# A change to a kernel

A Trainium2 kernel in raw Bass. Each change is traced through the code before it is run; then its result is given, and at the end why.

## The inputs

From the reference program:

~~~python
kernel_name = 'mk_flamingo_gated_d2_seqx_r2_d0c4ad'
~~~

The reference program's inputs, by name, type and shape:

~~~text
x: float32 [4, 1024, 1024]
ctx_2048: float32 [4, 1024, 1024]
g_xattn: float32 [2]
g_ffn: float32 [2]
L0_ffn_weight: float32 [1024, 1024]
L0_ffn_norm_weight: float32 [1024]
L1_ffn_router_w: float32 [1024, 8]
L1_ffn_Wa: float32 [8, 1024, 128]
L1_ffn_Wb: float32 [8, 128, 1024]
~~~

## The kernel

This version passes the check below. Parts that the changes do not touch are left out, as marked.

~~~python
from contextlib import ExitStack
import concourse.bass as bass
from concourse import mybir
P = 128
B, S, D = 4, 1024, 1024
TILES = B * S // P
PER_BATCH = S // P
KB = D // P
HALF = 512
E, RANK = 8, 128
HEAD_ROWS = 128
FP8_MAX, ACT_EPS, W_EPS = 448.0, 1e-4, 1e-6
LN_EPS, RMS_EPS = 1e-5, 1e-6
QP, SCALE_EPS = 127.0, 1e-5
NORM_EPS = 1e-12
AMP = 256.0
W_AMP = 2.0 ** 15
PROB_AMP = 1024.0
HID_SHRINK = 2.0 ** -12
ROUND_INT = 1.5 * 2.0 ** 23
ROUND_FP8 = 1.5 * 2.0 ** 20
# ... lines 22 to 28 stand in the diff
ACT = mybir.ActivationFunctionType
AX = mybir.AxisListType
# ... lines 31 to 42 stand in the diff
        self.sem, self.per = sem, per
    def at(self, tile, k=None, shift=0):
        return tile * self.per + (self.per * shift + (self.per if k is None else k))
# ... lines 46 to 51 stand in the diff
    def rows(t, tile):
        return t[ds(tile * P, P), :]
    with ExitStack() as stack:
        def sb(name, shape, dt=F32):
            return stack.enter_context(nc.sbuf_tensor(name, shape, dt))
        def signal(name, per=1):
            return Signal(stack.enter_context(nc.semaphore(name)), per)
        def signals(name, n, per=1):
            return [signal(f"{name}{i}", per) for i in range(n)]
        tern = sb("tern", [P, KB, D], F16)
        wa_hi, wa_lo = sb("wa_hi", [P, KB, D], F16), sb("wa_lo", [P, KB, D], F16)
        wb_hi, wb_lo = sb("wb_hi", [P, E, D], F16), sb("wb_lo", [P, E, D], F16)
        probs = sb("probs", [P, 2 * KB * D], F16)
        arena = [probs[:, 0:KB * D], probs[:, KB * D:]] + [sb(f"arena{i}", [P, KB * D], F16) for i in range(2, 4)]
        slot = [sb(f"slot{i}", [P, D]) for i in range(14)]
        gamma_b = sb("gamma_b", [P, D])
        rw_hl = sb("rw_hl", [P, KB, 2 * E], F16)
        gate_in, gate = sb("gate_in", [P, 4]), sb("gate", [P, 4])
        neg_half, neg_one = sb("neg_half", [P, TILES]), sb("neg_one", [P, 1])
        half_pow = sb("half_pow", [P, TILES])
        head_tab = sb("head_tab", [P, TILES, 3])
        row_tab = sb("row_tab", [P, TILES, 2])
        row_ab = sb("row_ab", [P, TILES])
# ... lines 75 to 78 left out
        def small(n=1):
            used[0] += n
            return tiny[:, used[0] - n:used[0]]
# ... lines 82 to 84 left out
        XP = [a2[:, i] for i in range(4)] + [a3[:, i] for i in range(3)]
        XS = a3[:, 3]
        XSTEP, CSTEP = XS.bitcast(BF16)[:, 0:D], slot[3][:].bitcast(BF16)[:, 0:D]
        XC = [slot[i] for i in range(3)]
        SQ, GSQ = slot[4], slot[10]
        XQ = lo_hi(slot[5])
# ... lines 91 to 110 stand in the diff
        cjunk = slot[13][:, HALF + 2 * BK:HALF + 3 * BK]
        cam = slot[13][:, HALF + 3 * BK:HALF + 3 * BK + 2 * PER_BATCH].rearrange("p (b i) -> p b i", b=2)
        diag = slot[13][:, D - 2 * P:D].bitcast(F16).rearrange("p (b n) -> p b n", b=2)
        cham, crh, cbm, crb = small(PER_BATCH), small(PER_BATCH), small(), small()
        cmx, cown, crec, crk = small(), small(), small(), small(2)
        cdq, ct2, cdh, cdl = small(), small(), small(), small()
        ecol = small(B)
        wst, wfin = small(3 * KB), small(4)
        wsum, wmax = small(), small()
        wsc, winv, wam, winvs, wamp, wab, ocol, rcol = (
            small(), small(), small(3), small(3), small(3), small(),
            small(), small())
        ea, ec, ejunk, eab = (slot[6][:, i * TILES:(i + 1) * TILES] for i in range(4))
        esum = small(2)
        gmax, gone, gsc, ginv, gq, wgate, c2col = (small() for i in range(7))
        X2, KX, T3, T4 = (slot[0], slot[1], slot[2]), slot[3], slot[5], slot[6]
        Y = T3
        Q2, Q2T = lo_hi(slot[7])
        QHL = (lo_hi(slot[8]), lo_hi(slot[9]))
        K2, V2 = ([arena[2][:, (4 * i + 2 * par) * D:(4 * i + 2 * par + 2) * D] for par in range(2)] for i in range(2))
        P2, T42 = [slot[i][:].bitcast(F16) for i in (12, 13)], slot[10][:].bitcast(F16)
# ... lines 132 to 135 left out
        KHL, VHL = [halves(k) for k in K2], [halves(v) for v in V2]
        PH, PL = [halves(p)[0] for p in P2], [halves(p)[1] for p in P2]
# ... lines 138 to 156 left out
        def blocks(ap):
            return ap.rearrange("p (k n) -> p k n", k=ap.shape[1] // P)
        def spread(ap, n=P):
# ... lines 160 to 166 stand in the diff
        c_s = signal("c_s", 2)
        x_in, x_st, x_ra, x_rs, x_xc = (signals("x_in", 2, 16), signal("x_st", 3), signal("x_ra"), signal("x_rs"),
# ... lines 169 to 183 stand in the diff
                                           signal("l3_lo"))
        kx_in, k_hi, k_lo, k_turned = signal("kx_in", 16), signal("k_hi"), signal("k_lo"), signal("k_turned", 16)
        s_sc, s_mx, s_nb, s_exp, s_ri = (signal("s_sc", 8), signal("s_mx", 8), signal("s_nb", 8),
                                         signal("s_exp", 8), signal("s_ri", 16))
        s_ph, s_pl, s_pv, s_x3 = signal("s_ph", 8), signal("s_pl", 8), signal("s_pv", 2), signal("s_x3", 2)
# ... lines 189 to 197 left out
        def weight_tile(kind, r):
            if kind == 0:
                return w0[ds(r * P, P), :]
            if kind == 1:
# ... lines 202 to 227 stand in the diff
            sp.dma_start(rw_raw, router_w.rearrange("(k p) e -> p k e", p=P)).then_inc(rw_in.sem, 16)
            def load_x(n):
                after(sp, x_xc, n - 2)
                if n >= X_RING:
                    sp.wait_ge(x1_out.sem, x1_out.at(n - X_RING))
                    sp.wait_ge(e_sq.sem, e_sq.at(n - X_RING))
                sp.dma_start(XP[n % X_RING], rows(x_rows, n)).then_inc(x_in[n % 2].sem, 16)
# ... lines 235 to 250 stand in the diff
                after(sp, mm1, n - 2)
                for i in range(2):
                    sp.dma_start_transpose(blocks(XT[n % 2][i]), XHL[n % 2][i]).then_inc(x_turned[n % 2].sem, 16)
            def turn_w0(r):
                sp.wait_ge(w_tern.sem, w_tern.at(r))
                sp.dma_start_transpose(tern[:, :, r * P:(r + 1) * P], W0T).then_inc(w_turned.sem, 16)
# ... lines 257 to 279 stand in the diff
            sp.wait_ge(w_lo_set.sem, w_lo_set.at(KB - 1))
            sp.dma_start(KX[:], rows(c_rows, 0)).then_inc(kx_in.sem, 16)
            sp.wait_ge(go.sem, 1)
            def load_k(n):
                after(sp, k_lo, n - 1)
                sp.dma_start(KX[:], rows(c_rows, n)).then_inc(kx_in.sem, 16)
# ... lines 286 to 347 left out
            sp.wait_ge(o_out.sem, o_out.at(TILES - 1))
        @block.gpsimd
        def _(pool):
            pool.memset(ident, 0.0).then_inc(ids.sem, 1)
            pool.memset(neg_half[:], -0.5)
            pool.memset(ones, 1.0).then_inc(ids.sem, 1)
            for e in range(E):
# ... lines 355 to 381 stand in the diff
                if n >= 2:
                    pool.wait_ge(x_turned[n % 2].sem, x_turned[n % 2].at(n // 2 - 1))
                pool.tensor_tensor(blocks(XHL[n % 2][1]), blocks(XQ[n % 2]), spread(xdl[:, n % 4]), ALU.mult)\
                    .then_inc(x_lo.sem, 1)
            def x_round(n):
                pool.wait_ge(x_u.sem, x_u.at(n))
                after(pool, x_hi, n - 2)
                after(pool, x_lo, n - 2)
                pool.tensor_tensor(XQ[n % 2], XC[n % 3][:], XSTEP, ALU.subtract).then_inc(x_q.sem, 1)
            def c_round(m):
                if m >= PER_BATCH:
                    pool.wait_ge(c_s.sem, c_s.at(m))
                    pool.tensor_tensor(C[m % C_RING], C[m % C_RING], CSTEP, ALU.add).then_inc(c_u.sem, 1)
                pool.wait_ge(c_u.sem, c_u.at(m))
                after(pool, c_fill, m - 2)
                pool.tensor_tensor(CQ[m % 2], C[m % C_RING], CSTEP, ALU.subtract).then_inc(c_q.sem, 1)
            def c_tables(b):
                heads = slice(b * PER_BATCH, (b + 1) * PER_BATCH)
                pool.wait_ge(cf_d.sem, cf_d.at(b, 8))
                pool.tensor_scalar(head_tab[:, heads, 0], crh[:], AMP, 1.0, ALU.mult, ALU.mult).then_inc(cf_tab.sem, 1)
                pool.tensor_scalar(head_tab[:, heads, 1], cham[:], HEAD_ROWS ** -0.5 / (AMP * AMP), 1.0, ALU.mult,
# ... lines 403 to 410 stand in the diff
                pool.tensor_tensor(wab[:], wam[:, 0:1], wam[:, 1:2], ALU.mult).then_inc(wf_pool.sem, 1)
                pool.tensor_scalar(rcol[:], wam[:, 2:3], 1.0 / (AMP * AMP), 1.0, ALU.mult, ALU.mult).then_inc(wf_pool.sem, 1)
                pool.tensor_scalar(wgate[:], wsc[:], gate[:, 2:3], 1.0 / QP, ALU.mult, ALU.mult).then_inc(wf_pool.sem, 1)
# ... lines 414 to 442 stand in the diff
                pool.tensor_scalar(a[:], mv[:, 1:2], LN_EPS, 1.0 / (AMP * AMP), ALU.add, ALU.mult).then_inc(p.sem, 1)
                pool.wait_ge(p.sem, p.at(n, 1))
                pool.tensor_tensor(rs[:], a[:], neg_half[:, 0:1], ALU.pow).then_inc(p.sem, 1)
                pool.wait_ge(p.sem, p.at(n, 2))
                pool.tensor_scalar(nb[:], mv[:, 0:1], rs[:], -1.0, ALU.mult, ALU.mult).then_inc(p.sem, 1)
            def query_low(n):
                pool.wait_ge(l3_hi.sem, l3_hi.at(n))
                pool.tensor_tensor(QHL[n % 2][1], T3[:], QHL[n % 2][0], ALU.subtract).then_inc(l3_lo.sem, 1)
# ... lines 451 to 468 left out
            for n in range(-1, TILES + 1):
# ... lines 470 to 492 left out
                if prev:
                    hidden_low(n - 1, 1)
                if cur:
# ... lines 496 to 507 stand in the diff
                                       scale=factors[:, k:k + 1])
                a.then_inc(sig.sem, 1)
            def centre(n):
                i = n % 2
                act.wait_ge(x_in[i].sem, x_in[i].at(n // 2))
                act.wait_ge(x_st.sem, x_st.at(n))
                after(act, x_q, n - 3)
                act.activation(XC[n % 3][:], XP[n % X_RING], ACT.Identity, bias=xmv[:, i, 0:1], scale=-1.0)\
                   .then_inc(x_xc.sem, 1)
            def x_scale(n):
                act.wait_ge(x_k.sem, x_k.at(n))
# ... lines 519 to 525 stand in the diff
            def c_scale(m):
                b, i = divmod(m, PER_BATCH)
                if i == 0:
                    act.wait_ge(cf_k.sem, cf_k.at(b))
                act.activation(C[m % C_RING], C[m % C_RING], ACT.Identity, scale=crk[:, b % 2:b % 2 + 1])\
                   .then_inc(c_v.sem, 1)
            def c_evict(m):
# ... lines 533 to 536 left out
                for part, (grain, sig) in enumerate(((FILL_HI, c_hi), (FILL_LO, c_lo))):
                    act.activation(w_out[part][b % 2][:, :, :, i * CHUNK:(i + 1) * CHUNK], filled[:, part], ACT.Identity,
                                   scale=1.0 / grain).then_inc(sig.sem, 1)
            def x1_square(n):
                act.wait_ge(e_st.sem, e_st.at(n))
                after(act, e_max, n - 1)
# ... lines 543 to 571 stand in the diff
                act.activation(KHL[n % 2][0], KX[:], ACT.Identity, scale=head_tab[:, n, 0:1]).then_inc(k_hi.sem, 1)
            def exp(n, c):
                act.wait_ge(s_mx.sem, s_mx.at(n, c + 1))
                act.activation(nbias[c % 2][:], nmx[c % 2][:], ACT.Identity, scale=head_tab[:, n, 1:2]).then_inc(s_nb.sem, 1)
# ... lines 576 to 580 left out
                act.activation(PF[c % 2], sc[:, c % 2, :], ACT.Exp, bias=nbias[c % 2][:], scale=head_tab[:, n, 1:2],
                               accum_out=rsum[c % 2][:]).then_inc(s_exp.sem, 1)
# ... lines 583 to 611 left out
            for n in range(-1, TILES + 1):
# ... lines 613 to 648 left out
                if cur:
                    prob_high(n, 6)
                    exp(n, 7)
# ... lines 652 to 658 stand in the diff
                pe.transpose(c_spread, wide, ident).then_inc(cf_spread.sem, 1)
            def fill(m):
                b, i = divmod(m, PER_BATCH)
                pe.wait_ge(c_q.sem, c_q.at(m))
# ... lines 663 to 672 left out
            def product(j, ks):
                w = j // PER_BATCH % 2
                hi, lo = XT[j % 2]
                for k in ks:
                    cols = slice(k * P, (k + 1) * P)
# ... lines 678 to 684 left out
            for j in range(FIRST, TILES):
                if is_x(j):
                    if j % PER_BATCH == 0:
                        pe.wait_ge(c_lo.sem, c_lo.at(j + PER_BATCH - 1))
                    pe.wait_ge(x_turned[j % 2].sem, x_turned[j % 2].at(j // 2))
                    after(pe, e_x1, j - 2)
                    product(j, range(KB // 2))
                if j in TABLE_STEPS:
# ... lines 693 to 698 stand in the diff
                    pe.wait_ge(wf_dve.sem, 8)
                    pe.wait_ge(c_lo.sem, c_lo.at(TILES - 1))
                    pe.transpose(w_spread, wide[0:4, :], ident[0:4, 0:4]).then_inc(wf_pe.sem, 1)
                if is_x(j):
                    product(j, range(KB // 2, KB)).then_inc(mm1.sem, 1)
                if is_c(j + C_FILL):
                    if j + C_FILL == W_TURN_AFTER + 1:
                        pe.wait_ge(wf_dve.sem, 6)
# ... lines 707 to 712 left out
            def three_pass_half(a, h, l_hi, l_lo, r_hi, r_lo, ks=range(KB)):
                cols = slice(h * HALF, (h + 1) * HALF)
# ... lines 715 to 736 left out
            def values(n, h, ks):
# ... lines 738 to 746 left out
                for j in ks:
                    cols = slice(j * P, (j + 1) * P)
# ... lines 749 to 790 left out
            every, early, late = range(KB), range(KB // 2), range(KB // 2, KB)
# ... lines 792 to 826 left out
        def _(dve):
# ... lines 828 to 843 left out
            def x_round_start(n):
                after(dve, x_q, n - 1)
                round_step(XC[n % 3][:], XSTEP, x_v, x_s, n)
                round_add(XC[n % 3][:], XSTEP, x_s, x_u, n)
            def c_round_start(m):
                after(dve, c_q, m - 1)
                round_step(C[m % C_RING], CSTEP, c_v, c_s, m)
                if m < PER_BATCH:
                    round_add(C[m % C_RING], CSTEP, c_s, c_u, m)
# ... lines 853 to 880 stand in the diff
                i = b % 2
                dve.wait_ge(cf_spread.sem, cf_spread.at(b))
                after(dve, cf_tab, b - 1)
                dve.tensor_reduce(csafe.rearrange("p (n k) -> p n k", k=KB),
                                  c_spread.rearrange("p (n h k) -> p n k h", h=2, k=KB), AX.X, ALU.max).then_inc(cf_d.sem, 1)
# ... lines 886 to 916 left out
            def finish_x1(n):
# ... lines 918 to 921 left out
                dve.scalar_tensor_tensor(out=XP[n % X_RING], in0=sc[:, n % 2, :], scalar=ecol[:, b:b + 1], in1=XP[n % X_RING],
                                         op0=ALU.mult, op1=ALU.add, accum_out=esum[:, i:i + 1]).then_inc(e_x1.sem, 1)
                dve.wait_ge(e_x1.sem, e_x1.at(n))
                dve.tensor_scalar(row_tab[:, n, 0:1], esum[:, i:i + 1], -1.0 / D, None, ALU.mult).then_inc(e_st.sem, 1)
            def x1_max(n):
# ... lines 927 to 936 stand in the diff
                dve.tensor_reduce(wfin[:, 0:1], wst[:, 0:KB], AX.X, ALU.add).then_inc(wf_dve.sem, 1)
                dve.tensor_reduce(wfin[:, 1:2], wst[:, KB:2 * KB], AX.X, ALU.max).then_inc(wf_dve.sem, 1)
                dve.tensor_reduce(wfin[:, 2:3], wst[:, 2 * KB:3 * KB], AX.X, ALU.max).then_inc(wf_dve.sem, 1)
                dve.tensor_reduce(wfin[:, 3:4], rw_raw, AX.XY, ALU.max, apply_absolute_value=True)\
                   .then_inc(wf_dve.sem, 1)
            def weight_widest():
                dve.wait_ge(wf_pe.sem, 1)
                dve.tensor_reduce(wmax[0:4, :], w_turn, AX.X, ALU.max).then_inc(wf_dve.sem, 1)
# ... lines 945 to 949 left out
            def weight_factors():
# ... lines 951 to 953 left out
                dve.wait_ge(wf_dve.sem, 9)
                dve.reciprocal(winv[:], wsc[:])
                dve.reciprocal(winvs[:], wam[:]).then_inc(wf_dve.sem, 1)
            def router_split():
                dve.wait_ge(wf_pool.sem, 5)
                dve.tensor_scalar(rw_hl[:, :, 0:E], rw_raw, wamp[:, 2:3], None, ALU.mult).then_inc(wf_dve.sem, 1)
                dve.wait_ge(wf_dve.sem, 11)
                dve.scalar_tensor_tensor(out=rw_hl[:, :, E:2 * E], in0=rw_raw, scalar=wamp[:, 2:3],
# ... lines 962 to 980 stand in the diff
            c_factors(0)
            for j in range(FIRST, LAST + 1):
# ... lines 983 to 997 stand in the diff
                if is_c(j + C_ROUND):
# ... lines 999 to 1012 stand in the diff
                if j == PREP:
                    router_split()
# ... lines 1015 to 1021 stand in the diff
            dve.tensor_reduce(gone[0:1, :], g_turn, AX.X, ALU.max).then_inc(g_dve.sem, 1)
            dve.wait_ge(g_dve.sem, 2)
            dve.tensor_scalar(wide[0:1, :], ones[0:1, :], gone[0:1, :], None, ALU.mult).then_inc(g_dve.sem, 1)
            dve.wait_ge(g_pe.sem, 2)
            dve.tensor_scalar(gsc[:], g_spread, SCALE_EPS, None, ALU.max).then_inc(g_dve.sem, 1)
            dve.wait_ge(g_dve.sem, 4)
            dve.reciprocal(ginv[:], gsc[:]).then_inc(g_dve.sem, 1)
            dve.wait_ge(g_dve.sem, 5)
# ... lines 1030 to 1056 left out
            def key_low(n):
                dve.wait_ge(k_hi.sem, k_hi.at(n))
                hi, lo = KHL[n % 2]
# ... lines 1060 to 1068 left out
            def finish_x3(n, h):
                cols = slice(h * HALF, (h + 1) * HALF)
# ... lines 1071 to 1108 left out
            def weigh_hidden(n, h):
                cols = slice(h * HALF, (h + 1) * HALF)
# ... lines 1111 to 1116 left out
            def finish_x4(n, h):
                cols = slice(h * HALF, (h + 1) * HALF)
# ... lines 1119 to 1195 left out
~~~

## The check

Each version is built for the chip and then run in the instruction-level simulator with its race detector on. The run must end, and the outputs must be finite and agree with the reference within bounds. A version can fail by a data race, a semaphore race, a deadlock, NaN or inf, wrong values, a read of memory that it has not written, or a refusal by the build. The simulator fills memory that was never written with NaN and refuses most reads of bytes that still belong to an earlier tile. The race detector takes semaphore waits and drains, with what follows from them, as order. Queue order serves between TensorE's matmuls and transposes, except in the row-tile case below; on another engine it does not order a compute instruction's write after an earlier compute instruction's read, whatever the distance. It also counts as data races, when nothing orders them, two engines on one PSUM bank and 32-partition quadrant, reads included; two matmuls from different row tiles of one tiling mode into one bank and quadrant; and two Pool instructions in which different Q7 cores both read or both write the same 16 partitions, the cores being counted from each operand's start partition. A wait on an engine's compute instruction covers its earlier compute instructions. Most reads of SBUF or PSUM bytes last written under another tensor's name are refused, padding included.

## Change 1, to the kernel above

~~~diff
--- before.py
+++ after.py
@@ -22,7 +22,7 @@
 FP8_MIN_NORMAL = 2.0 ** -6
 EXP_MASK = 0x7F80
 SPLIT7 = 2.0 ** 17 + 1.0
-TINY = 1e-30
+TINY = 1e-17
 F32, F16, BF16 = mybir.dt.float32, mybir.dt.float16, mybir.dt.bfloat16
 U32, U16 = mybir.dt.uint32, mybir.dt.uint16
 ALU = mybir.AluOpType
@@ -31,12 +31,16 @@
 ds = bass.ds
 FIRST, LAST = -11, TILES + 1
 C_SCALE, C_ROUND, C_FILL, C_EVICT, C_MAX = 11, 10, 9, 8, 19
-STAT, PREP = 9, 24
+PREP = 24
 X_RING, C_RING = 7, 11
 GROUPS, GROUP_ROWS, CHUNK = 16, 64, 8
 TABLE_STEPS = tuple(PER_BATCH * b - 11 for b in range(1, B))
 C_BEFORE_TURN = {b: PER_BATCH * b - 11 + C_EVICT if b else -1 for b in range(B)}
 W_TURN_AFTER = PREP - 3 + C_EVICT
+STAT_STEPS = 21
+C_GROUPS = ((0, 4), (4, 4), (8, 3))
+C_PAIRS = {11: 2, 12: 0, 13: 2, 14: 0}
+X_EARLY, NORM_COLS = 2, 4
 FILL_HI, FILL_LO = 2.0 ** 6, 2.0 ** 14
 class Signal:
     def __init__(self, sem, per):
@@ -46,6 +50,7 @@
 def flamingo_two_layers(nc, x, ctx_in, g_xattn, g_ffn, w0, gamma, router_w, wa, wb, out):
     x_rows = x.rearrange("b s d -> (b s) d")
     c_rows = ctx_in.rearrange("b s d -> (b s) d")
+    c_columns = ctx_in.rearrange("b (s r) (k q) -> b k s r q", s=GROUPS, k=KB)
     c_sets = ctx_in.rearrange("b (s r) (k q) -> b r s k q", s=GROUPS, k=KB)
     o_rows = out.rearrange("b s d -> (b s) d")
     x1_rows = nc.dram_tensor("x1_scratch", (B * S, D), F32, kind="Internal").ap()
@@ -91,20 +96,27 @@
         XHL = [lo_hi(slot[6]), lo_hi(slot[7])]
         XT = [lo_hi(slot[8]), lo_hi(slot[9])]
         WST = [slot[11], slot[12]]
-        W0, WA_RAW, WB_RAW = slot[11], slot[12], slot[3]
+        RAW = [slot[11][:], slot[12][:], slot[3][:]]
         ident = slot[13][:, 0:P]
         rw_raw = slot[13][:, P:P + KB * E].rearrange("p (k e) -> p k e", k=KB)
         ones = slot[13][:, 256:256 + P]
         wide = slot[13][:, 384:HALF]
         W0T = slot[13][:, HALF:D].bitcast(F16)
+        PREP_LATE = ((4, 25), (5, 26), (6, 27))
         rings = [quarters(t[:].rearrange("p e n -> p (e n)").bitcast(F32)) for t in (tern, wb_hi, wb_lo)]
         C = [ring[:, i] for ring in rings for i in range(4)][:C_RING]
         CQ = lo_hi(rings[2][:, 3])
+        RAW_EARLY = [rings[1][:, 2], rings[1][:, 3], rings[2][:, 2]]
+        RAW_LATE = [XP[slot_x] for slot_x, _ in PREP_LATE]
+        def raw(kind, r):
+            if r % 2 == 0:
+                return RAW[kind]
+            return (RAW_EARLY if r < KB // 2 else RAW_LATE)[kind]
         w_hi = [wa_hi[:], arena[0][:].rearrange("p (k n) -> p k n", k=KB)]
         w_lo = [wa_lo[:], arena[1][:].rearrange("p (k n) -> p k n", k=KB)]
         xst, xmv, xa_, xrstd = small(12), sb("xmv", [P, 2, 2]), small(), small(2)
         xam, xsafe, xrec, xk = small(KB), sb("xsafe", [P, 2, KB]), small(KB), sb("xk", [P, 2, KB])
-        xd, xt1, xt2 = small(KB), small(KB), small(KB)
+        xt2, eps8, top8x = small(KB), small(KB), small(KB)
         xdh, xdl = (slot[13][:, 192 + i * 32:224 + i * 32].rearrange("p (a k) -> p a k", a=4) for i in range(2))
         BK = PER_BATCH * KB
         own_block, csafe = slot[13][:, HALF:HALF + BK], slot[13][:, HALF + BK:HALF + 2 * BK]
@@ -160,7 +172,7 @@
             return ap.unsqueeze(2).to_broadcast([P, ap.shape[1], n])
         const_in, ids, gates, rw_in = signal("const_in", 16), signal("ids"), signal("gates"), signal("rw_in", 16)
         gsq, blocked = signal("gsq"), signal("blocked")
-        c_in = signals("c_in", C_RING, 16 * CHUNK)
+        c0_in, c_in = signals("c0_in", len(C_GROUPS), 16 * KB), signals("c_in", C_RING, 16 * CHUNK)
         ca_max, cf_wide, cf_spread = signal("ca_max"), signal("cf_wide", 2), signal("cf_spread")
         cf_d, cf_k, cf_diag, cf_tab = signal("cf_d", 12), signal("cf_k"), signal("cf_diag", 2), signal("cf_tab", 4)
         c_v, c_u, c_q, c_fill, c_hi, c_lo = (signal(f"c_{n}") for n in ("v", "u", "q", "fill", "hi", "lo"))
@@ -169,15 +181,16 @@
                                         signal("x_xc"))
         x_am, x_k, x_v, x_s, x_u, x_q = (signal("x_am", 3), signal("x_k"), signal("x_v"), signal("x_s", 2), signal("x_u"),
                                          signal("x_q"))
-        x_d, x_hi, x_lo, x_turned = signal("x_d", 5), signal("x_hi"), signal("x_lo"), signals("x_turned", 2, 32)
+        x_d, x_hi, x_lo, x_turned = signal("x_d", 3), signal("x_hi"), signal("x_lo"), signals("x_turned", 2, 32)
         mm1, e_x1, x1_out, e_st, e_sq, e_max = (signal("mm1"), signal("e_x1"), signal("x1_out", 16), signal("e_st"),
                                                 signal("e_sq"), signal("e_max"))
         st_in, st_red = signals("st_in", 2, 16), signal("st_red")
         wf_dve, wf_pe, wf_pool = signal("wf_dve"), signal("wf_pe"), signal("wf_pool")
-        wp_in, w_n, w_clip, w_tern, w_turned = (signal("wp_in", 48), signal("w_n"), signal("w_clip"), signal("w_tern"),
+        wf_root = signal("wf_root")
+        wp_in, w_n, w_clip, w_tern, w_turned = (signals("wp_in", 2, 48), signal("w_n"), signal("w_clip"), signal("w_tern"),
                                                 signal("w_turned", 16))
         w_hi_set, w_lo_set = signal("w_hi_set", 2), signal("w_lo_set", 2)
-        g_pool, g_dve, g_pe, go = signal("g_pool"), signal("g_dve"), signal("g_pe"), signal("go")
+        g_pool, g_dve, g_pe, go = signal("g_pool", 3), signal("g_dve"), signal("g_pe"), signal("go")
         xa_in, s2_y, s2_qt, s2_mm, s2_x2 = (signals("xa_in", 3, 16), signal("s2_y", 3), signal("s2_qt", 16),
                                             signal("s2_mm"), signal("s2_x2"))
         l3_st, l3_p, l3_t, l3_hi, l3_lo = (signal("l3_st", 3), signal("l3_p", 3), signal("l3_t"), signal("l3_hi"),
@@ -202,26 +215,57 @@
                 return wa[:, ds(r * P, P), :].rearrange("e k r -> k e r")
             return wb[ds(r, 1), :, :].rearrange("e r n -> (e r) n")
         def weight_slot(t, kind):
-            return t[:].rearrange("p (e r) -> p e r", e=E) if kind == 1 else t[:]
+            return t.rearrange("p (e r) -> p e r", e=E) if kind == 1 else t
         def after(eng, sig, tile, k=None):
             if tile >= 0:
                 eng.wait_ge(sig.sem, sig.at(tile, k))
         def is_x(n):
             return 0 <= n < TILES
+        def maxima_of(j):
+            return [m for m in range(PER_BATCH, TILES)
+                    if j == (min(m - C_MAX + 1, -4) if m < 2 * PER_BATCH else m - C_MAX)]
+        def stats_of(j):
+            return [t for t in range(3 * KB) if t * STAT_STEPS // (3 * KB) == j]
         def is_c(m, start=0):
             return start <= m < TILES
         def load_c_rows(eng, m, r):
             b, i = divmod(m, PER_BATCH)
             ring = c_in[m % C_RING]
             eng.dma_start(C[m % C_RING][:, r * P:(r + 1) * P], c_sets[b, i * CHUNK + r]).then_inc(ring.sem, 16)
+        def load_c_columns(eng, m, count, k, sig):
+            b, i = divmod(m, PER_BATCH)
+            at = m % C_RING
+            ring = (tern, wb_hi, wb_lo)[at // 4][:].rearrange("p e n -> p (e n)").bitcast(F32)
+            dst = ring[k::KB, (at % 4) * D:(at % 4 + count) * D].rearrange("p (r q) -> p r q", q=P)
+            src = c_columns[b, k][:, i * CHUNK:(i + count) * CHUNK]
+            eng.dma_start(dst, src).then_inc(sig.sem, 16)
+        def c_loaded(eng, m):
+            for g, (first, count) in enumerate(C_GROUPS):
+                if first <= m < first + count:
+                    eng.wait_ge(c0_in[g].sem, c0_in[g].at(0))
+                    return
+            if C_PAIRS.get(m, 1) == 0:
+                m -= 1
+            earlier = [k for k in range(C_RING, m) if k % C_RING == m % C_RING and C_PAIRS.get(k, 1)]
+            eng.wait_ge(c_in[m % C_RING].sem, c_in[m % C_RING].at(len(earlier)))
         @block.sync
         def _(sp):
             def load_c(m):
-                after(sp, c_q, m - C_RING)
-                for r in range(CHUNK):
-                    load_c_rows(sp, m, r)
-            for m in range(0, PER_BATCH, 2):
-                load_c(m)
+                count = C_PAIRS.get(m, 1)
+                if count == 0:
+                    return
+                after(sp, c_q, m + count - 1 - C_RING)
+                if count == 2:
+                    for k in range(KB):
+                        load_c_columns(sp, m, count, k, c_in[m % C_RING])
+                else:
+                    for r in range(CHUNK):
+                        load_c_rows(sp, m, r)
+            for n in range(X_EARLY):
+                sp.dma_start(XP[n], rows(x_rows, n)).then_inc(x_in[n].sem, 16)
+            for g, (first, count) in enumerate(C_GROUPS):
+                for k in range(KB // 2):
+                    load_c_columns(sp, first, count, k, c0_in[g])
             sp.dma_start(gate_in[:, 0:2], g_xattn.partition_broadcast(P)).then_inc(const_in.sem, 16)
             sp.dma_start(gate_in[:, 2:4], g_ffn.partition_broadcast(P)).then_inc(const_in.sem, 16)
             sp.dma_start(gamma_b[:], gamma.partition_broadcast(P)).then_inc(const_in.sem, 16)
@@ -235,16 +279,20 @@
             def load_stat(t):
                 kind, r = divmod(t, KB)
                 after(sp, st_red, t - 2)
-                sp.dma_start(weight_slot(WST[t % 2], kind), weight_tile(kind, r)).then_inc(st_in[t % 2].sem, 16)
+                sp.dma_start(weight_slot(WST[t % 2][:], kind), weight_tile(kind, r)).then_inc(st_in[t % 2].sem, 16)
             def load_prep(r):
-                if r == 0:
+                if r < 2:
                     sp.wait_ge(st_red.sem, st_red.at(3 * KB - 1))
                     sp.wait_ge(c_q.sem, c_q.at(TILES - 1))
                 else:
-                    sp.wait_ge(w_lo_set.sem, w_lo_set.at(r - 1))
-                    sp.wait_ge(w_tern.sem, w_tern.at(r - 1))
-                for kind, t in enumerate((W0, WA_RAW, WB_RAW)):
-                    sp.dma_start(weight_slot(t, kind), weight_tile(kind, r)).then_inc(wp_in.sem, 16)
+                    sp.wait_ge(w_lo_set.sem, w_lo_set.at(r - 2))
+                    sp.wait_ge(w_tern.sem, w_tern.at(r - 2))
+                for kind in range(3):
+                    if r % 2 and r > KB // 2:
+                        tile = PREP_LATE[kind][1]
+                        sp.wait_ge(x1_out.sem, x1_out.at(tile))
+                        sp.wait_ge(e_sq.sem, e_sq.at(tile))
+                    sp.dma_start(weight_slot(raw(kind, r), kind), weight_tile(kind, r)).then_inc(wp_in[r % 2].sem, 16)
             def turn_x(n):
                 sp.wait_ge(x_hi.sem, x_hi.at(n))
                 sp.wait_ge(x_lo.sem, x_lo.at(n))
@@ -257,23 +305,25 @@
             def store_x1(n):
                 sp.wait_ge(e_x1.sem, e_x1.at(n))
                 sp.dma_start(rows(x1_rows, n), XP[n % X_RING]).then_inc(x1_out.sem, 16)
-            load_c(PER_BATCH)
+            for n in range(X_EARLY):
+                turn_x(n)
+            load_x(2)
+            load_x(3)
             for j in range(FIRST, LAST + 1):
-                if is_x(j + 5):
+                if is_x(j + 5) and j + 5 > 3:
                     load_x(j + 5)
-                if is_c(j + C_MAX + 1, PER_BATCH + 1):
+                if is_c(j + C_MAX + 1, C_RING):
                     load_c(j + C_MAX + 1)
-                if STAT - 1 <= j < STAT + 11:
-                    load_stat(2 * (j - STAT + 1))
-                    load_stat(2 * (j - STAT + 1) + 1)
-                if PREP - 1 <= j < PREP - 1 + KB:
-                    load_prep(j - PREP + 1)
-                if is_x(j + 1):
+                for t in stats_of(j + 1):
+                    load_stat(t)
+                if is_x(j + 1) and j + 1 >= X_EARLY:
                     turn_x(j + 1)
                 if PREP <= j < PREP + KB:
                     turn_w0(j - PREP)
                 if is_x(j - 1):
                     store_x1(j - 1)
+                if PREP - 2 <= j < PREP - 2 + KB:
+                    load_prep(j - PREP + 2)
             sp.wait_ge(x1_out.sem, x1_out.at(TILES - 1))
             for n in range(3):
                 sp.dma_start(X2[n][:], rows(x1_rows, n)).then_inc(xa_in[n].sem, 16)
@@ -355,27 +405,18 @@
                 pool.memset(experts[:, e:e + 1], float(e))
             pool.memset(neg_one[:], -1.0)
             pool.memset(half_pow[:], 0.5)
-            pool.wait_ge(ids.sem, 2)
+            pool.memset(eps8, ACT_EPS)
+            pool.memset(top8x, FP8_MAX).then_inc(ids.sem, 1)
+            pool.wait_ge(ids.sem, 3)
             pool.affine_select(out=ident, in_=ident, compare_op=ALU.not_equal, fill=1.0, base=0,
                                pattern=[[-1, P]], channel_multiplier=1).then_inc(ids.sem, 1)
-            pool.wait_ge(gates.sem, 1)
             def x_rstd(n):
                 i = n % 2
                 pool.wait_ge(x_st.sem, x_st.at(n))
+                after(pool, x_rs, n - 1)
                 pool.tensor_scalar(xa_[:], xmv[:, i, 1:2], LN_EPS, 1.0, ALU.add, ALU.mult).then_inc(x_ra.sem, 1)
                 pool.wait_ge(x_ra.sem, x_ra.at(n))
                 pool.tensor_tensor(xrstd[:, i:i + 1], xa_[:], neg_half[:, 0:1], ALU.pow).then_inc(x_rs.sem, 1)
-            def x_factors(n):
-                pool.wait_ge(x_am.sem, x_am.at(n, 2))
-                pool.tensor_scalar(xd[:], xsafe[:, n % 2], -AMP / FP8_MAX, 1.0, ALU.mult, ALU.mult).then_inc(x_d.sem, 1)
-                pool.wait_ge(x_d.sem, x_d.at(n, 1))
-                pool.tensor_scalar(xt1[:], xd[:], SPLIT7, 1.0, ALU.mult, ALU.mult).then_inc(x_d.sem, 1)
-                pool.wait_ge(x_d.sem, x_d.at(n, 2))
-                pool.tensor_tensor(xt2[:], xt1[:], xd[:], ALU.subtract).then_inc(x_d.sem, 1)
-                pool.wait_ge(x_d.sem, x_d.at(n, 3))
-                pool.tensor_tensor(xdh[:, n % 4], xt1[:], xt2[:], ALU.subtract).then_inc(x_d.sem, 1)
-                pool.wait_ge(x_d.sem, x_d.at(n, 4))
-                pool.tensor_tensor(xdl[:, n % 4], xd[:], xdh[:, n % 4], ALU.subtract).then_inc(x_d.sem, 1)
             def x_low(n):
                 pool.wait_ge(x_q.sem, x_q.at(n))
                 pool.wait_ge(x_d.sem, x_d.at(n))
@@ -403,8 +444,20 @@
                                    ALU.mult).then_inc(cf_tab.sem, 1)
                 pool.tensor_scalar(head_tab[:, heads, 2], cham[:], gate[:, 1:2], 1.0 / (AMP * PROB_AMP), ALU.mult,
                                    ALU.mult).then_inc(cf_tab.sem, 1)
-                pool.tensor_scalar(ecol[:, b:b + 1], cbm[:], gate[:, 0:1], 1.0 / (AMP * W_AMP), ALU.mult,
+                pool.tensor_scalar(ecol[:, b:b + 1], cbm[:], gate[:, 0:1], -1.0 / (FP8_MAX * W_AMP), ALU.mult,
                                    ALU.mult).then_inc(cf_tab.sem, 1)
+            def weight_roots():
+                pool.wait_ge(wf_dve.sem, 4)
+                pool.tensor_tensor(wfin[:, 1:3], wfin[:, 1:3], half_pow[:, 0:2], ALU.pow).then_inc(wf_root.sem, 1)
+            def row_norms(first, count):
+                cols = slice(first, first + count)
+                pool.wait_ge(e_sq.sem, e_sq.at(first + count - 1))
+                pool.tensor_scalar(ea[:, cols], row_tab[:, cols, 1], (1.0 + RMS_EPS) / D, RMS_EPS * LN_EPS, ALU.mult,
+                                   ALU.add).then_inc(g_pool.sem, 1)
+                pool.wait_ge(g_pool.sem, g_pool.at(first // NORM_COLS, 1))
+                pool.tensor_tensor(ec[:, cols], ea[:, cols], neg_half[:, cols], ALU.pow).then_inc(g_pool.sem, 1)
+                pool.wait_ge(e_max.sem, e_max.at(first + count - 1))
+                pool.tensor_tensor(eab[:, cols], row_ab[:, cols], half_pow[:, cols], ALU.pow).then_inc(g_pool.sem, 1)
             def weight_factors():
                 pool.wait_ge(wf_dve.sem, 10)
                 pool.tensor_scalar(wamp[:], winvs[:], AMP, 1.0, ALU.mult, ALU.mult).then_inc(wf_pool.sem, 1)
@@ -414,29 +467,31 @@
                 pool.wait_ge(wf_pool.sem, 2)
                 pool.tensor_scalar(ocol[:], wab[:], gate[:, 3:4], 1.0 / (AMP ** 3 * HID_SHRINK), ALU.mult,
                                    ALU.mult).then_inc(wf_pool.sem, 1)
+            for n in range(X_EARLY):
+                x_rstd(n)
+            for n in range(X_EARLY):
+                x_round(n)
+                x_low(n)
+            pool.wait_ge(gates.sem, 1)
             c_tables(0)
             for j in range(FIRST, LAST + 1):
-                if is_x(j + 1):
+                if is_x(j + 1) and j + 1 >= X_EARLY:
                     x_low(j + 1)
-                if is_x(j + 4):
+                if is_x(j + 4) and j + 4 >= X_EARLY:
                     x_rstd(j + 4)
-                if is_x(j + 3):
-                    x_factors(j + 3)
                 if j in TABLE_STEPS:
                     c_tables((j + 11) // PER_BATCH)
                 if j == PREP - 1:
                     weight_factors()
-                if is_x(j + 2):
+                if j == PREP - 3:
+                    weight_roots()
+                if is_x(j + 2) and j + 2 >= X_EARLY:
                     x_round(j + 2)
                 if is_c(j + C_ROUND):
                     c_round(j + C_ROUND)
-            pool.wait_ge(e_sq.sem, e_sq.at(TILES - 1))
-            pool.tensor_scalar(ea[:], row_tab[:, :, 1], (1.0 + RMS_EPS) / D, RMS_EPS * LN_EPS, ALU.mult,
-                               ALU.add).then_inc(g_pool.sem, 1)
-            pool.wait_ge(g_pool.sem, 1)
-            pool.tensor_tensor(ec[:], ea[:], neg_half[:], ALU.pow).then_inc(g_pool.sem, 1)
-            pool.wait_ge(e_max.sem, e_max.at(TILES - 1))
-            pool.tensor_tensor(eab[:], row_ab[:], half_pow[:], ALU.pow).then_inc(g_pool.sem, 1)
+                if PREP <= j < PREP + TILES // NORM_COLS - 1:
+                    row_norms((j - PREP) * NORM_COLS, NORM_COLS)
+            row_norms(TILES - NORM_COLS, NORM_COLS)
             pool.wait_ge(go.sem, 1)
             def ln_factors(n, st, p, mv, a, rs, nb):
                 pool.wait_ge(st.sem, st.at(n))
@@ -496,12 +551,9 @@
                     row_factor(n, 7)
         @block.scalar
         def _(act):
-            for m in range(1, PER_BATCH, 2):
-                for r in range(CHUNK):
-                    load_c_rows(act, m, r)
-            act.wait_ge(const_in.sem, 48)
-            act.activation(gate[:], gate_in[:], ACT.Tanh).then_inc(gates.sem, 1)
-            act.activation(GSQ[:], gamma_b[:], ACT.Square).then_inc(gsq.sem, 1)
+            for g, (first, count) in enumerate(C_GROUPS):
+                for k in range(KB // 2, KB):
+                    load_c_columns(act, first, count, k, c0_in[g])
             def by_block(dst, src, factors, sig):
                 for k in range(KB):
                     a = act.activation(dst[:, k * P:(k + 1) * P], src[:, k * P:(k + 1) * P], ACT.Identity,
@@ -519,7 +571,7 @@
                 by_block(XC[n % 3], XC[n % 3], xk[:, n % 2], x_v)
             def x_high(n):
                 act.wait_ge(x_q.sem, x_q.at(n))
-                act.wait_ge(x_d.sem, x_d.at(n, 4))
+                act.wait_ge(x_d.sem, x_d.at(n, 2))
                 if n >= 2:
                     act.wait_ge(x_turned[n % 2].sem, x_turned[n % 2].at(n // 2 - 1))
                 by_block(XHL[n % 2][0], XQ[n % 2], xdh[:, n % 4], x_hi)
@@ -543,29 +595,46 @@
                 act.activation(SQ[:], XP[n % X_RING], ACT.Square, bias=row_tab[:, n, 0:1],
                                accum_out=row_tab[:, n, 1:2]).then_inc(e_sq.sem, 1)
             def weight_high(r):
-                act.wait_ge(wp_in.sem, wp_in.at(r))
-                act.activation(W0[:], W0[:], ACT.Identity, scale=winv[:]).then_inc(w_n.sem, 1)
-                act.activation(wa_hi[:, r, :], WA_RAW[:], ACT.Identity, scale=wamp[:, 0:1]).then_inc(w_hi_set.sem, 1)
-                act.activation(wb_hi[:, r, :], WB_RAW[:], ACT.Identity, scale=wamp[:, 1:2]).then_inc(w_hi_set.sem, 1)
+                act.wait_ge(wp_in[r % 2].sem, wp_in[r % 2].at(r // 2))
+                if r >= KB // 2:
+                    act.wait_ge(w_lo_set.sem, w_lo_set.at(KB // 2 - 1))
+                act.activation(raw(0, r), raw(0, r), ACT.Identity, scale=winv[:]).then_inc(w_n.sem, 1)
+                act.activation(wa_hi[:, r, :], raw(1, r), ACT.Identity, scale=wamp[:, 0:1]).then_inc(w_hi_set.sem, 1)
+                act.activation(wb_hi[:, r, :], raw(2, r), ACT.Identity, scale=wamp[:, 1:2]).then_inc(w_hi_set.sem, 1)
+            def weight_stat(t):
+                act.wait_ge(st_in[t % 2].sem, st_in[t % 2].at(t // 2))
+                act.activation(WST[t % 2][:], WST[t % 2][:], ACT.Abs if t < KB else ACT.Square,
+                               accum_out=wst[:, t:t + 1]).then_inc(st_red.sem, 1)
+            for n in range(X_EARLY):
+                centre(n)
+            for n in range(X_EARLY):
+                x_scale(n)
+            for n in range(X_EARLY):
+                x_high(n)
+            act.wait_ge(const_in.sem, 48)
+            act.activation(gate[:], gate_in[:], ACT.Tanh).then_inc(gates.sem, 1)
+            act.activation(GSQ[:], gamma_b[:], ACT.Square).then_inc(gsq.sem, 1)
             for j in range(FIRST, LAST + 1):
                 if j == PREP:
                     act.wait_ge(wf_pool.sem, 5)
                     act.wait_ge(mm1.sem, mm1.at(PREP - 1))
                     act.wait_ge(c_q.sem, c_q.at(TILES - 1))
-                if is_x(j + 1):
+                if is_x(j + 1) and j + 1 >= X_EARLY:
                     x_high(j + 1)
                 if is_c(j + C_EVICT):
                     c_evict(j + C_EVICT)
-                if is_x(j + 3):
+                if is_x(j + 3) and j + 3 >= X_EARLY:
                     x_scale(j + 3)
-                if is_x(j + 4):
+                if is_x(j + 4) and j + 4 >= X_EARLY:
                     centre(j + 4)
                 if is_c(j + C_SCALE):
                     c_scale(j + C_SCALE)
+                if is_x(j - 1):
+                    x1_square(j - 1)
+                for t in stats_of(j):
+                    weight_stat(t)
                 if PREP <= j < PREP + KB:
                     weight_high(j - PREP)
-                if is_x(j - 1):
-                    x1_square(j - 1)
             act.wait_ge(go.sem, 1)
             def key_high(n):
                 act.wait_ge(kx_in.sem, kx_in.at(n))
@@ -652,7 +721,7 @@
                     prob_high(n, 7)
         @block.tensor
         def _(pe):
-            pe.wait_ge(ids.sem, 3)
+            pe.wait_ge(ids.sem, 4)
             def c_spread_max(b):
                 pe.wait_ge(cf_wide.sem, cf_wide.at(b))
                 after(pe, c_lo, C_BEFORE_TURN[b])
@@ -693,6 +762,7 @@
                     c_spread_max((j + 11) // PER_BATCH)
                 if j == PREP - 3:
                     pe.wait_ge(wf_dve.sem, 4)
+                    pe.wait_ge(wf_root.sem, 1)
                     pe.wait_ge(c_lo.sem, c_lo.at(W_TURN_AFTER))
                     pe.transpose(w_turn, wfin[:], ident).then_inc(wf_pe.sem, 1)
                 if j == PREP - 1:
@@ -853,28 +923,43 @@
             def x_stats(n):
                 i = n % 2
                 dve.wait_ge(x_in[i].sem, x_in[i].at(n // 2))
+                after(dve, x_st, n - 1)
                 row_stats(XP[n % X_RING], xst, xmv[:, i], x_st, n)
             def x_max(n):
                 i = n % 2
                 dve.wait_ge(x_xc.sem, x_xc.at(n))
+                after(dve, x_k, n - 1)
+                after(dve, x_d, n - 1)
                 dve.tensor_reduce(xam[:], blocks(XC[n % 3][:]), AX.X, ALU.max, apply_absolute_value=True)\
                    .then_inc(x_am.sem, 1)
                 dve.wait_ge(x_am.sem, x_am.at(n, 1))
                 dve.wait_ge(x_rs.sem, x_rs.at(n))
-                dve.tensor_scalar(xsafe[:, i], xam[:], xrstd[:, i:i + 1], ACT_EPS, ALU.mult, ALU.max).then_inc(x_am.sem, 1)
+                dve.scalar_tensor_tensor(out=xsafe[:, i], in0=xam[:], scalar=xrstd[:, i:i + 1], in1=eps8, op0=ALU.mult,
+                                         op1=ALU.max).then_inc(x_am.sem, 1)
                 dve.wait_ge(x_am.sem, x_am.at(n, 2))
                 dve.reciprocal(xrec[:], xsafe[:, i]).then_inc(x_am.sem, 1)
                 dve.wait_ge(x_am.sem, x_am.at(n, 3))
-                dve.tensor_scalar(xk[:, i], xrec[:], xrstd[:, i:i + 1], FP8_MAX, ALU.mult, ALU.mult).then_inc(x_k.sem, 1)
+                dve.scalar_tensor_tensor(out=xk[:, i], in0=xrec[:], scalar=xrstd[:, i:i + 1], in1=top8x, op0=ALU.mult,
+                                         op1=ALU.mult).then_inc(x_k.sem, 1)
+                x_factors(n)
+            def x_factors(n):
+                d, hi, lo = xsafe[:, n % 2], xdh[:, n % 4], xdl[:, n % 4]
+                dve.scalar_tensor_tensor(out=xt2[:], in0=d, scalar=SPLIT7, in1=d, op0=ALU.mult,
+                                         op1=ALU.subtract).then_inc(x_d.sem, 1)
+                dve.wait_ge(x_d.sem, x_d.at(n, 1))
+                dve.scalar_tensor_tensor(out=hi, in0=d, scalar=SPLIT7, in1=xt2[:], op0=ALU.mult,
+                                         op1=ALU.subtract).then_inc(x_d.sem, 1)
+                dve.wait_ge(x_d.sem, x_d.at(n, 2))
+                dve.tensor_tensor(lo, d, hi, ALU.subtract).then_inc(x_d.sem, 1)
             def c_max(m):
                 b, i = divmod(m, PER_BATCH)
-                dve.wait_ge(c_in[m % C_RING].sem, c_in[m % C_RING].at(m // C_RING))
+                c_loaded(dve, m)
                 dve.tensor_reduce(cam[:, b % 2, i:i + 1], C[m % C_RING], AX.X, ALU.max, apply_absolute_value=True)\
                    .then_inc(ca_max.sem, 1)
             def c_widest(b):
                 dve.wait_ge(ca_max.sem, ca_max.at(PER_BATCH * (b + 1) - 1))
                 dve.tensor_reduce(cmx[:], cam[:, b % 2, :], AX.X, ALU.max).then_inc(cf_wide.sem, 1)
-                dve.wait_ge(ids.sem, 3)
+                dve.wait_ge(ids.sem, 4)
                 dve.wait_ge(cf_wide.sem, cf_wide.at(b, 1))
                 dve.tensor_scalar(wide, ones, cmx[:], None, ALU.mult).then_inc(cf_wide.sem, 1)
             def c_factors(b):
@@ -927,10 +1012,6 @@
                 dve.wait_ge(e_sq.sem, e_sq.at(n))
                 dve.tensor_tensor_reduce(out=SQ[:], in0=SQ[:], in1=GSQ[:], scale=1.0, scalar=0.0, op0=ALU.mult,
                                          op1=ALU.max, accum_out=row_ab[:, n:n + 1]).then_inc(e_max.sem, 1)
-            def weight_stat(t):
-                dve.wait_ge(st_in[t % 2].sem, st_in[t % 2].at(t // 2))
-                dve.tensor_reduce(wst[:, t:t + 1], WST[t % 2][:], AX.X, ALU.add if t < KB else ALU.max,
-                                  apply_absolute_value=True).then_inc(st_red.sem, 1)
             def weight_sums():
                 dve.wait_ge(st_red.sem, st_red.at(3 * KB - 1))
                 dve.wait_ge(rw_in.sem, 16)
@@ -962,19 +1043,28 @@
                                          in1=rw_hl[:, :, 0:E], op0=ALU.mult, op1=ALU.subtract).then_inc(wf_dve.sem, 1)
             def ternary_round(r):
                 dve.wait_ge(w_n.sem, w_n.at(r))
-                dve.tensor_scalar(W0[:], W0[:], 1.0, -1.0, ALU.min, ALU.max).then_inc(w_clip.sem, 1)
+                w = raw(0, r)
+                dve.tensor_scalar(w, w, 1.0, -1.0, ALU.min, ALU.max).then_inc(w_clip.sem, 1)
                 dve.wait_ge(w_clip.sem, w_clip.at(r))
                 after(dve, w_turned, r - 1)
-                dve.tensor_scalar(W0T, W0[:], ROUND_INT, ROUND_INT, ALU.add, ALU.subtract).then_inc(w_tern.sem, 1)
+                dve.tensor_scalar(W0T, w, ROUND_INT, ROUND_INT, ALU.add, ALU.subtract).then_inc(w_tern.sem, 1)
             def weight_low(r):
                 dve.wait_ge(w_hi_set.sem, w_hi_set.at(r))
-                for t, raw, hi, col in ((wa_lo, WA_RAW, wa_hi, 0), (wb_lo, WB_RAW, wb_hi, 1)):
-                    dve.scalar_tensor_tensor(out=t[:, r, :], in0=raw[:], scalar=wamp[:, col:col + 1], in1=hi[:, r, :],
+                for kind, t, hi, col in ((1, wa_lo, wa_hi, 0), (2, wb_lo, wb_hi, 1)):
+                    dve.scalar_tensor_tensor(out=t[:, r, :], in0=raw(kind, r), scalar=wamp[:, col:col + 1], in1=hi[:, r, :],
                                              op0=ALU.mult, op1=ALU.subtract).then_inc(w_lo_set.sem, 1)
-            dve.wait_ge(ids.sem, 3)
+            dve.wait_ge(ids.sem, 4)
             dve.tensor_reduce(own_block.rearrange("p (n k) -> p n k", k=KB),
                               ident.rearrange("p (n h k) -> p n k h", h=2, k=KB), AX.X, ALU.max).then_inc(blocked.sem, 1)
-            for m in range(PER_BATCH):
+            for n in range(X_EARLY):
+                x_stats(n)
+            for n in range(X_EARLY):
+                x_max(n)
+            for m in range(PER_BATCH // 2):
+                c_max(m)
+            for n in range(X_EARLY):
+                x_round_start(n)
+            for m in range(PER_BATCH // 2, PER_BATCH):
                 c_max(m)
             dve.wait_ge(blocked.sem, 1)
             c_widest(0)
@@ -983,15 +1073,15 @@
                 if j == 1:
                     dve.wait_ge(const_in.sem, 48)
                     dve.wait_ge(gsq.sem, 1)
-                if is_x(j + 3):
+                if is_x(j + 3) and j + 3 >= X_EARLY:
                     x_max(j + 3)
-                if is_x(j + 4):
+                if is_x(j + 4) and j + 4 >= X_EARLY:
                     x_stats(j + 4)
                 if is_x(j - 2):
                     x1_max(j - 2)
                 if j == PREP - 1:
                     weight_factors()
-                if is_x(j + 2):
+                if is_x(j + 2) and j + 2 >= X_EARLY:
                     x_round_start(j + 2)
                 if j in TABLE_STEPS:
                     c_factors((j + 11) // PER_BATCH)
@@ -999,14 +1089,11 @@
                     c_round_start(j + C_ROUND)
                 if is_x(j - 1):
                     finish_x1(j - 1)
-                if is_c(j + C_MAX, PER_BATCH):
-                    c_max(j + C_MAX)
+                for m in maxima_of(j):
+                    c_max(m)
                 if j + 1 in TABLE_STEPS:
                     c_widest((j + 12) // PER_BATCH)
-                if STAT <= j < STAT + 12:
-                    weight_stat(2 * (j - STAT))
-                    weight_stat(2 * (j - STAT) + 1)
-                if j == STAT + 11:
+                if j == STAT_STEPS - 1:
                     weight_sums()
                 if j == PREP - 3:
                     weight_widest()
@@ -1015,7 +1102,7 @@
                 if PREP <= j < PREP + KB:
                     ternary_round(j - PREP)
                     weight_low(j - PREP)
-            dve.wait_ge(g_pool.sem, 3)
+            dve.wait_ge(g_pool.sem, g_pool.at(TILES // NORM_COLS - 1))
             dve.tensor_tensor_reduce(out=ejunk[:], in0=eab[:], in1=ec[:], scale=1.0, scalar=0.0, op0=ALU.mult,
                                      op1=ALU.max, accum_out=gmax[:]).then_inc(g_dve.sem, 1)
             dve.wait_ge(g_pe.sem, 1)
~~~

### Trace

1. The hunks in diff order.
- Constants: `TINY` becomes 1e-17. `STAT` goes; `STAT_STEPS`, `C_GROUPS`, `C_PAIRS`, `X_EARLY`, `NORM_COLS` arrive.
- `c_columns`: another view of the context in DRAM.
- Buffers: `RAW`, `RAW_EARLY` (wb_hi quarters 2, 3 and wb_lo quarter 2), `RAW_LATE` (XP slots 4, 5, 6), `raw(kind, r)`; `eps8` and `top8x` replace `xd` and `xt1`.
- Signals: `c0_in`, `x_d` now 3 per tile, `wf_root`, `wp_in` split in two, `g_pool` 3 per group.
- SP: context loads by column or pair, early x loads and turns, `load_prep` double-buffered and placed after `store_x1`.
- Pool: constants, `x_factors` removed, `weight_roots`, `row_norms`, early x work.
- ACT: half of the first context loads, `weight_stat`, early x work, `weight_high` on `raw`.
- PE: `ids` 4 and `wf_root` waits.
- DVE: `x_factors`, `c_loaded`, `maxima_of`, early x work, `ternary_round` and `weight_low` on `raw`.

2. Constants and `ids`. Increments of `ids` are ident, ones, `top8x` and the affine select, so 4. Pool waits 3 before the select. A wait on DVE for 4 therefore covers the memsets of `eps8` and `top8x`. The use of `TINY` is in lines left out; its effect cannot be judged.

3. Context groups: are all 128 partitions written? `ring[k::KB]` takes 16 partitions for each k; SP has k 0 to 3 and ACT has k 4 to 7. Each group receives 8 × 16 = 128, and `c0_in` has per = 16 × 8 = 128. Partition s·8+k gets block k, as with `c_sets`. Group (8,3) fills wb_lo quarters 0 to 2, leaving quarter 3 for `CQ`.

4. Pairs. m=11 writes slots 0 and 1 after `c_q(1)`; m=13 writes slots 2 and 3 after `c_q(3)`. `c_loaded` for m=12 uses m=11's semaphore at 128. For m=23 (slot 1) the earlier 12 is filtered by `C_PAIRS.get(k, 1)`, so it waits for 128, the first use of `c_in[1]`. For m=22 it waits for 256. The counts agree with the loads.

5. Early x order. DVE runs `x_stats` 0, 1 and `x_max` 0, 1; Pool runs `x_rstd` 0, 1; ACT runs `centre` 0, 1 and `x_scale` 0, 1. `x_round_start(1)` needs `x_q(0)`, which Pool gives after `x_u(0)`. `x_high` needs `x_q` and `x_d.at(n, 2)`. Is there a cycle with the gates? Pool waits `gates` only after `x_low(1)`, and ACT gives `gates` after `x_high(1)`, which needs only Pool's `x_round(1)` and DVE. The order runs through.

6. The split on DVE: xt2 = d·S − d, then hi = d·S − xt2, lo = d − hi, each with a wait on the previous one. The old factor −AMP/FP8_MAX has moved into `ecol`: (1/(AMP·W_AMP))·(−AMP/FP8_MAX) = −1/(FP8_MAX·W_AMP), as written. Reuse of `xt2` and `xsafe` follows `after(dve, x_d, n - 1)`; reuse of `xdh[n%4]` follows `x_xc(n)`, which ACT signals after `x_high(n-4)`.

7. Weight statistics: t=23 falls at j = 23·21//24 = 20, and `weight_sums` runs at j=20. `weight_roots` at Pool j=21 waits `wf_dve` 4, and PE waits `wf_root` 1 before the transpose. The squares are summed, maximised, then rooted over `wfin[:, 1:3]`; the printed reduction takes MAX and accum sums, so a sum of squares may be the new definition's input. That accumulation suits a bound by the root of a sum of squares rather than a maximum, and the scale only has to be matched later.

8. `RAW_EARLY` serves r=1 and 3. Its quarters overlap wb_hi rows 4 to 7 and wb_lo rows 4, 5. Can `weight_high(4)` overwrite raw data still being read? It waits `w_lo_set.at(KB // 2 - 1)`, r=3, after `ternary_round(3)` on DVE; a wait on an engine's compute instruction covers its earlier compute instructions. `weight_low(4)` then waits `w_hi_set(4)`. Order exists. `load_prep` 0 and 1 wait for `c_q(31)`, so the C ring is free.

9. `RAW_LATE` serves r=5 and 7. The XP slots: 25%7=4, 26%7=5, 27%7=6, so the tiles named are the last in those slots. Can SP satisfy its own waits? `load_prep(j - PREP + 2)` with PREP=24 gives r=0 at j=22, r=1 at j=23, r=2 at j=24, r=5 at j=27. The condition `if r % 2 and r > KB // 2` holds first for r=5.

10. SP at j=27 issues `store_x1(26)` from `if is_x(j - 1): store_x1(j - 1)`, then `load_prep(5)`. Kind 0 waits `x1_out.at(25)` = 416; kind 1 waits `x1_out.at(26)` = 432; both are reachable, since stores 0 to 26 make 27 × 16 = 432. Kind 2 waits `x1_out.at(27)` = 27·16+16 = 448.

11. Who gives the last 16? The only printed increment of `x1_out` is in `store_x1`, and tile 27's store stands at j=28 on the same SP stream, behind this wait. TILES = 32 and LAST = 33 do not alter these trips. No other engine's printed code issues an `x1_out` increment. SP therefore waits for its own later instruction, whatever the timing of the others.

12. Consequences: `turn_w0(4)` onward and `turn_x(29)` are behind the stuck wait, so PE's tile 29 and ACT's `weight_high(5)` (its `wp_in[1]` reaches 256 plus two DMAs, below 384) also stop.

13. `row_norms`: the loop gives groups 0 to 6 at j=24 to 30, and the last call gives group 7; DVE waits `g_pool.at(7)` = 24 = 8 × 3. The counts agree.

14. Weighing: the sum-of-squares question in step 7 concerns values and would show only at the end. The self-wait in steps 9 to 11 is certain on every schedule and comes before any output. The run is expected to stop at SP's j=27, with `x1_out` at 432 against 448: a deadlock.

Verdict before the run: it deadlocks (chance of passing: 3 in 100).

### Result

The version failed with a data race.

~~~text
RaceCondition: Single-core race (core 0)
WRITE(slot6) without proper synchronization with prior op READ(slot6) that updates x_turned0 to 400, but this WRITE only waited on x_turned0 >= 384. The prior op is SDMA packets on HWDGE queue of SP (qSPDynamicHW) engines 0,1,2,3,4,5,6,7,8,9,10,11,12,13,14,15 (#294 on engine 0).
Prior Instruction I-555 :  SP DmaTransposeAnt wait:S[mm1]>=23 out=[dt.float16@slot8_set:[[2048, 128], [128, 8], [1, 128]]] in=[dt.float16@slot6_set:[[2048, 128], [1, 1024]]] tile_src_rows=16 tile_src_cols=128  update:S[x_turned0]+=16
Current Instruction I-2728 :  PL TensorScalarPtr wait:S[e_sq]>=4 out=[dt.float32@slot6_set:[[1024, 128], [1, 4]]] in=[dt.float32@row_tab_set+1:[[64, 128], [2, 4]], 0.0009765634765625, 0.000000000010000000000000001] op0=AluOpType.mult reverse0=False op1=AluOpType.add reverse1=False apply_transpose=False is_tensor_scalar_addr=False is_scalar_tensor_tensor=False is_tensor_tensor_scan=False negate_second_output=False  update:S[g_pool]++1
  Fi
~~~

## Trying a fix

Pool's `TensorScalarPtr`, the current instruction, waits `e_sq` >= 4 and writes four columns of slot6: that is `row_norms(0, 4)` writing `ea`. The prior SP transpose waits `mm1` >= 23, so it is `turn_x(24)`, reading `XHL[0]` from slot6; its first half takes `x_turned0` to 400, and Pool only has 384. `ea`, `ec` and `eab` lie in `slot[6]`, which was safe after the loop. The change's call at `PREP` sets the fault off. They need bytes that no turn uses: `XSTEP` takes 512 words of `XS`, and the other half is likely free. Steps 9 to 11 also hold: `load_prep(5)` needs 448 before `store_x1(27)`. A later trip must serve it. Its waits for 416 and 432 would not count stores in flight, so all kinds should wait for tile 27. The message is cut at its end.

~~~diff
--- before.py
+++ after.py
@@ -133,5 +133,5 @@
             small(), small(), small(3), small(3), small(3), small(),
             small(), small())
-        ea, ec, ejunk, eab = (slot[6][:, i * TILES:(i + 1) * TILES] for i in range(4))
+        ea, ec, ejunk, eab = (XS[:, HALF + i * TILES:HALF + (i + 1) * TILES] for i in range(4))
         esum = small(2)
         gmax, gone, gsc, ginv, gq, wgate, c2col = (small() for i in range(7))
@@ -290,5 +290,5 @@
                 for kind in range(3):
                     if r % 2 and r > KB // 2:
-                        tile = PREP_LATE[kind][1]
+                        tile = PREP_LATE[-1][1]
                         sp.wait_ge(x1_out.sem, x1_out.at(tile))
                         sp.wait_ge(e_sq.sem, e_sq.at(tile))
@@ -323,6 +323,6 @@
                 if is_x(j - 1):
                     store_x1(j - 1)
-                if PREP - 2 <= j < PREP - 2 + KB:
-                    load_prep(j - PREP + 2)
+                if PREP - 1 <= j < PREP - 1 + KB:
+                    load_prep(j - PREP + 1)
             sp.wait_ge(x1_out.sem, x1_out.at(TILES - 1))
             for n in range(3):
~~~

The norm columns take words 512 to 639 of `XS`, apart from `XSTEP` and every `XHL`, with no new allocation. `load_prep(5)` moves to j=28, behind `store_x1(27)`, so 448 can be reached and counts every store issued; store 28 follows that wait. `weight_high(5)` comes at j=29, and the two raw sets stay. The risks are a left-out user of the rest of `XS`, an early writer of `arena[3]`, and the values from the summed squares of step 7. Chance of passing: 77 in 100.

The patched version passed the check.

The pass confirms the two repairs together; neither was run alone, and the patched version was not run on a chip. It cures the fault. That the upper half of `XS` is free was a guess at left-out lines, borne out in the simulator. All eight `load_prep` calls lose one trip of lead, though `load_prep(0)` to `load_prep(4)` do not wait for late stores and could have kept the trips that the change gave them.

## Why change 1 failed

The deciding rule is the check's: a compute instruction's write after the read of a DMA that SP issued needs a wait that covers the read.

In the kernel before the change the same write waited `e_sq.at(TILES - 1)`. `e_sq` follows `e_st`, and so `finish_x1(31)`, which uses PE's product of tile 31. If the left-out start of `finish_x1` waits for `mm1` of that tile, as that use requires, the write also follows PE's earlier waits on every transpose.

A chip would be harmed: the Trainium skill's overview calls unsynchronised concurrent access to one memory a real hazard. By the code, too, `x_high(28)`, which waits for Pool's `x_round(28)` of j = 26, overwrites the norms finished at j = 24 and 25.

The trace in hindsight. Step 13 counted `g_pool` and never asked where `ea`, `ec` and `eab` lie. The quoted allocation, beside `XHL = [lo_hi(slot[6]), lo_hi(slot[7])]` and x tiles that run to 31, showed the conflict. Dropping the wait on the last tile's square was the clue.

The self-wait of steps 9 to 11 recounts correctly, but it was not run by itself, because the race stopped the run first; step 14 ranked it without that race. The patched version lacks it: `load_prep(j - PREP + 1)` puts r = 5 at j = 28, after `store_x1(27)`.

Step 12's numbers are wrong: `wp_in[1]` has per = 48, so it stands at 96 + 32 = 128 against 144, not 256 against 384.

To carry over. When a computation moves from after a loop into it, look up the storage of each result and check who still reads or writes those bytes during the loop. The wait it used to follow may have been what guarded an overlay.
